# A change to a kernel

A Trainium2 kernel in Tile for eight cores. Each change is traced through the code before it is run; then its result is given, and at the end why.

## The inputs

From the reference program:

~~~python
kernel_name = 'mk_conv_seq_d1_conv_nhwc512_e2e14b'
_drawn_inputs = setup_float32
def setup_float32(seed: int = 0):
    np.random.seed(seed)
    _w = jnp.asarray
    def _rec_inputs():
        import jax
        import jax.numpy as jnp
        _gk = jax.random.key(0)
        x = 7.22e-05 + 1 * jax.random.normal(jax.random.fold_in(_gk, 1), (16, 32, 32, 512), jnp.float32)
        return x
    x = _rec_inputs()
    def _L0_conv_setup():
        import jax, jax.numpy as jnp
        import numpy as np
        GROUPS = 32
        EPS = 0.001
        def group_norm(x, gamma, beta):
            B, H, W, C = x.shape
            g = GROUPS
            xg = x.reshape(B, H, W, g, C // g)
            mean = jnp.mean(xg, axis=(1, 2, 4), keepdims=True)
            var = jnp.var(xg, axis=(1, 2, 4), keepdims=True)
            xn = (xg - mean) * jax.lax.rsqrt(var + EPS)
            xn = xn.reshape(B, H, W, C)
            return xn * gamma + beta
        key = jax.random.key(0)
        ks = jax.random.split(key, 8)
        B, H, W, C = (16, 32, 32, 512)
        s = C ** (-0.5)
        return {'x': jax.random.normal(ks[0], (B, H, W, C), jnp.float32), 'gamma': jnp.ones((C,), jnp.float32), 'beta': jnp.zeros((C,), jnp.float32), 'wq': jax.random.normal(ks[1], (C, C), jnp.float32) * s, 'bq': jnp.zeros((C,), jnp.float32), 'wk': jax.random.normal(ks[2], (C, C), jnp.float32) * s, 'bk': jnp.zeros((C,), jnp.float32), 'wv': jax.random.normal(ks[3], (C, C), jnp.float32) * s, 'bv': jnp.zeros((C,), jnp.float32), 'wp': jax.random.normal(ks[4], (C, C), jnp.float32) * s, 'bp': jnp.zeros((C,), jnp.float32), 'index': 0}
    _L0_conv_all = _L0_conv_setup()
    _L0_conv_in = {k: v for k, v in _L0_conv_all.items() if k in ('gamma', 'beta', 'wq', 'bq', 'wk', 'bk', 'wv', 'bv', 'wp', 'bp', )}
    del _L0_conv_all
    return {
        "x": x,
        "L0_conv_gamma": _L0_conv_in["gamma"],
        "L0_conv_beta": _L0_conv_in["beta"],
        "L0_conv_wq": _L0_conv_in["wq"],
        "L0_conv_bq": _L0_conv_in["bq"],
        "L0_conv_wk": _L0_conv_in["wk"],
        "L0_conv_bk": _L0_conv_in["bk"],
        "L0_conv_wv": _L0_conv_in["wv"],
        "L0_conv_bv": _L0_conv_in["bv"],
        "L0_conv_wp": _L0_conv_in["wp"],
        "L0_conv_bp": _L0_conv_in["bp"],
    }
def setup_float32(seed=0):
    import zlib
    import numpy as np
    out = dict(_drawn_inputs(seed))
    spreads = {'L0_conv_gamma': (1.0, 0.2),
     'L0_conv_beta': (0.0, 0.1),
     'L0_conv_bq': (0.0, 0.8),
     'L0_conv_bk': (0.0, 0.8),
     'L0_conv_bv': (0.0, 0.1),
     'L0_conv_bp': (0.0, 0.1)}
    factors = {}
    for name, (base, spread) in spreads.items():
        noise = np.random.default_rng([zlib.crc32(name.encode()), seed]).standard_normal(out[name].shape)
        drawn = base * np.exp(spread * noise) if base else spread * noise
        out[name] = jnp.asarray(drawn.astype(out[name].dtype))
    for name, factor in factors.items():
        out[name] = (out[name] * factor).astype(out[name].dtype)
    return out
def setup_inputs():
    return {k: jnp.asarray(v).astype(jnp.bfloat16) for k, v in setup_float32(0).items()}
~~~

## The kernel

This version passes the check below.

~~~python
import ml_dtypes
import numpy as np
import concourse.bass as bass
import concourse.tile as tile
from concourse import mybir
from concourse.libnrt import (
    PhysicalAddress,
    get_dma_mask_from_physical,
    logical_to_physical_core_id,
)
BF = mybir.dt.bfloat16
F32 = mybir.dt.float32
ACTF = mybir.ActivationFunctionType
OP = mybir.AluOpType
ENG = mybir.EngineType
N_CORES = 8
NB = 2
N = 1024
C = 512
KT = 4
NT = 8
EPS = 0.001
QB = 256
NQ = N // QB
HC = C // 2
PW = HC // 2 + 2
def input_shard_spec():
    row4 = (("core_a", "core_b"), None)
    return {
        "x": (("core_a", "core_b", "hbm"), None, None, None),
        "L0_conv_wq": row4,
        "L0_conv_wv": row4,
        "L0_conv_wk": ("hbm", None),
        "L0_conv_wp": (None, "hbm"),
        "L0_conv_bp": ("hbm",),
    }
def kernel(tc, ins, outs):
    nc = tc.nc
    x = ins["x"].rearrange("b h w c -> b (h w) c")
    out = outs[0].rearrange("b h w c -> b (h w) c")
    out_v = out.rearrange("(r b) (p j) c -> b p r j c", b=NB, j=NT)
    PE = nc.tensor
    V = nc.vector
    S = nc.scalar
    G = nc.gpsimd
    groups = [list(range(N_CORES))]
    scale = float(C) ** -0.5
    with (
        tc.tile_pool(name="const", bufs=1) as cp,
        tc.tile_pool(name="big", bufs=1) as bp,
        tc.tile_pool(name="recv", bufs=1) as rp,
        tc.tile_pool(name="work", bufs=2) as wk_,
        tc.tile_pool(name="small", bufs=2) as sp,
        tc.tile_pool(name="psA", bufs=3, space=bass.MemoryType.PSUM) as psA,
        tc.tile_pool(name="psT", bufs=2, space=bass.MemoryType.PSUM) as psT,
        tc.tile_pool(name="psO", bufs=2, space=bass.MemoryType.PSUM) as psO,
        tc.tile_pool(name="psS", bufs=1, space=bass.MemoryType.PSUM) as psS,
        tc.manual_schedule(engines={ENG.PE}),
    ):
        ident = cp.tile([128, 128], BF, name="ident")
        ident_f = cp.tile([128, 128], F32, name="ident_f")
        grpm = cp.tile([128, 128], F32, name="grpm")
        ident_d = nc.inline_tensor(np.eye(128).astype(ml_dtypes.bfloat16), name="ident_c")
        identf_d = nc.inline_tensor(np.eye(128, dtype=np.float32), name="identf_c")
        grp_d = nc.inline_tensor(
            np.kron(np.eye(8), np.full((16, 16), 1.0 / 16)).astype(np.float32), name="grp_c"
        )
        wq_sh = cp.tile([128, C], BF, name="wq_sh")
        wk_sh = cp.tile([128, 2, C], BF, name="wk_sh")
        wv_sh = cp.tile([128, C], BF, name="wv_sh")
        wp_sh = cp.tile([128, KT, HC], BF, name="wp_sh")
        x_sb = [bp.tile([128, NT, C], BF, name=f"x_sb{b}") for b in range(NB)]
        x_src = [x[b].rearrange("(p j) c -> p j c", j=NT) for b in range(NB)]
        nc.scalar.dma_start(ident[:], ident_d[:])
        nc.sync.dma_start(wk_sh[:], ins["L0_conv_wk"].rearrange("(i p) d -> p i d", p=128))
        nc.sync.dma_start(wq_sh[:], ins["L0_conv_wq"][:, :])
        for q in range(4):
            nc.sync.dma_start(x_sb[0][:, 2 * q : 2 * q + 2], x_src[0][:, 2 * q : 2 * q + 2])
        nc.sync.dma_start(wv_sh[:], ins["L0_conv_wv"][:, :])
        nc.sync.dma_start(wp_sh[:], ins["L0_conv_wp"].rearrange("(k p) d -> p k d", p=128))
        for q in range(2):
            nc.sync.dma_start(x_sb[1][:, 4 * q : 4 * q + 4], x_src[1][:, 4 * q : 4 * q + 4])
        vecs = {}
        for v, n in (("bq", KT), ("gamma", KT), ("beta", KT), ("bv", KT), ("bp", 2)):
            vecs[v] = cp.tile([128, n], BF, name=f"vec_{v}")
        nc.gpsimd.dma_start(vecs["bq"][:], ins["L0_conv_bq"].rearrange("(k p) -> p k", p=128))
        nc.gpsimd.dma_start(grpm[:], grp_d[:])
        for v in ("gamma", "beta", "bv", "bp"):
            nc.gpsimd.dma_start(vecs[v][:], ins[f"L0_conv_{v}"].rearrange("(k p) -> p k", p=128))
        nc.scalar.dma_start(ident_f[:], identf_d[:])
        ones_f = cp.tile([128, 1], F32, name="ones_f")
        V.memset(ones_f[:], 1.0)
        ones_b = cp.tile([128, 1], BF, name="ones_b")
        V.memset(ones_b[:], 1.0)
        negh = cp.tile([128, KT], F32, name="negh")
        V.memset(negh[:], -0.5)
        payA = cp.tile([128, PW], F32, name="payA")
        payM = cp.tile([128, PW], F32, name="payM")
        GA32 = cp.tile([128, N_CORES, PW], F32, name="GA")
        GM32 = cp.tile([128, N_CORES, PW], F32, name="GM")
        GA = GA32[:].rearrange("p r w -> p (r w)").bitcast(BF).rearrange("p (r w) -> p r w", r=N_CORES)
        GM = GM32[:].rearrange("p r w -> p (r w)").bitcast(BF).rearrange("p (r w) -> p r w", r=N_CORES)
        wqT = cp.tile([128, KT, 128], BF, name="wqT")
        wkT = cp.tile([128, KT, HC], BF, name="wkT")
        wvT = cp.tile([128, KT, 128], BF, name="wvT")
        def tr128(dst, src):
            pt = psA.tile([128, KT, 128], BF, name="pa")
            for k in range(KT):
                PE.transpose(pt[:, k], src[:, k * 128 : (k + 1) * 128], ident[:])
            S.copy(dst, pt[:])
        def product(pay, lT, r):
            pa = psA.tile([128, HC], F32, name="pa")
            for k in range(KT):
                PE.matmul(pa[:], lT[:, k], r[:, k], start=(k == 0), stop=(k == KT - 1))
            V.tensor_copy(pay[:, : HC // 2].bitcast(BF), pa[:])
        def vec_product(w, v):
            pu = psS.tile([128, 2], F32, name="pg")
            for i in range(2):
                for k in range(KT):
                    PE.matmul(
                        pu[:, i : i + 1], w[:, k, i * 128 : (i + 1) * 128],
                        v[:, k : k + 1], start=(k == 0), stop=(k == KT - 1),
                    )
            return pu
        for i in range(2):
            tr128(wkT[:, :, i * 128 : (i + 1) * 128], wk_sh[:, i])
        tr128(wqT[:], wq_sh[:])
        product(payA, wqT, wkT)
        pu = vec_product(wkT, vecs["bq"])
        V.tensor_copy(payA[:, HC // 2 :], pu[:])
        xT = [bp.tile([128, KT, N], BF, name=f"xT{b}") for b in range(NB)]
        xnT = [bp.tile([128, KT, N], BF, name=f"xnT{b}") for b in range(NB)]
        def transpose_x(b, q):
            pt = psT.tile([128, KT, 2, 128], BF, name="pt")
            for jj in range(2):
                for ct in range(KT):
                    PE.transpose(
                        pt[:, ct, jj], x_sb[b][:, 2 * q + jj, ct * 128 : (ct + 1) * 128], ident[:]
                    )
            S.copy(
                xT[b][:, :, q * 256 : (q + 1) * 256],
                pt[:].rearrange("p k j n -> p k (j n)"),
            )
        gram = psO.tile([128, KT, 128], F32, name="po")
        sums = psO.tile([128, KT], F32, name="po")
        for q in range(4):
            transpose_x(0, q)
            for j in (2 * q, 2 * q + 1):
                for ct in range(KT):
                    blk = x_sb[0][:, j, ct * 128 : (ct + 1) * 128]
                    PE.matmul(gram[:, ct], blk, blk, start=(j == 0 and ct == 0),
                              stop=(j == NT - 1), skip_group_check=True)
                    PE.matmul(sums[:, ct : ct + 1], blk, ones_b[:],
                              start=(j == 0 and ct == 0), stop=(j == NT - 1),
                              skip_group_check=True)
        me0 = sp.tile([128, 2, KT], F32, name="me")
        junk = sp.tile([128, 128], F32, name="junk", bufs=1)
        for ct in range(KT):
            V.scalar_tensor_tensor(
                junk[:], gram[:, ct], 1.0 / N, ident_f[:], OP.mult, OP.mult,
                accum_out=me0[:, 1, ct : ct + 1],
            )
        V.tensor_scalar(me0[:, 0], sums[:], 1.0 / N, None, OP.mult)
        gam_f = cp.tile([128, KT], F32, name="gam_f")
        bet_f = cp.tile([128, KT], F32, name="bet_f")
        def finish_norm(b, me):
            pg = psS.tile([128, 2, KT], F32, name="pg")
            PE.matmul(pg[:], grpm[:], me[:], start=True, stop=True)
            gm = sp.tile([128, 2, KT], F32, name="gm")
            V.tensor_copy(gm[:], pg[:])
            m2 = sp.tile([128, KT], F32, name="m2")
            V.tensor_tensor(m2[:], gm[:, 0], gm[:, 0], OP.mult)
            ve = sp.tile([128, KT], F32, name="ve")
            V.scalar_tensor_tensor(ve[:], gm[:, 1], EPS, m2[:], OP.add, OP.subtract)
            rs = sp.tile([128, KT], F32, name="rs")
            G.tensor_tensor(rs[:], ve[:], negh[:], OP.pow)
            sc = sp.tile([128, KT], F32, name="sc")
            V.tensor_tensor(sc[:], rs[:], gam_f[:], OP.mult)
            nb = sp.tile([128, KT], F32, name="nb")
            V.tensor_tensor(nb[:], gm[:, 0], sc[:], OP.mult)
            V.tensor_tensor(nb[:], bet_f[:], nb[:], OP.subtract)
            for ct in range(KT):
                V.tensor_scalar(
                    xnT[b][:, ct], xT[b][:, ct], sc[:, ct : ct + 1], nb[:, ct : ct + 1],
                    OP.mult, OP.add,
                )
        V.tensor_copy(gam_f[:], vecs["gamma"][:])
        V.tensor_copy(bet_f[:], vecs["beta"][:])
        finish_norm(0, me0)
        tr128(wvT[:], wv_sh[:])
        product(payM, wvT, wp_sh)
        pc = vec_product(wp_sh, vecs["bv"])
        bp_f = cp.tile([128, 2], F32, name="bp_f")
        V.tensor_copy(bp_f[:], vecs["bp"][:])
        V.tensor_tensor(payM[:, HC // 2 :], pc[:], bp_f[:], OP.add)
        with tc.collective(
            replica_groups=groups, shared_outs=[GA32[:], GM32[:]], sems=2,
            alternate_barrier_sems=True,
        ) as cc:
            incA = cc.remote_dma_broadcast_einops(
                GA32[:], payA[:], remote_sem=cc.sems[0], repeat="R p f -> S p R f"
            )
            incM = cc.remote_dma_broadcast_einops(
                GM32[:], payM[:], remote_sem=cc.sems[1], repeat="R p f -> S p R f"
            )
            cc.wait_inc(cc.sems[0], incA, acquire=[GA32[:]])
            cc.wait_inc(cc.sems[1], incM, acquire=[GM32[:]])
        for q in range(4):
            transpose_x(1, q)
        crow = cp.tile([128, C], F32, name="crow")
        def make_crow():
            cb = cp.tile([128, KT, 128], F32, name="cb")
            pcr = psA.tile([128, C], F32, name="pa")
            for ct in range(KT):
                src = GM32[:, ct // 2, HC // 2 + ct % 2 : HC // 2 + ct % 2 + 1]
                V.tensor_copy(cb[:, ct], src.broadcast_to([128, 128]))
            for ct in range(KT):
                PE.matmul(pcr[:, ct * 128 : (ct + 1) * 128], cb[:, ct], ident_f[:],
                          start=True, stop=True)
            V.tensor_copy(crow[:], pcr[:])
        def project_t(b):
            tT = wk_.tile([128, KT, N], BF, name="tT")
            for h in range(2):
                for ct in range(KT):
                    pa = psA.tile([128, 512], F32, name="pa")
                    for k in range(KT):
                        PE.matmul(
                            pa[:], GA[:, 2 * k + ct // 2, (ct % 2) * 128 : (ct % 2) * 128 + 128],
                            xnT[b][:, k, h * 512 : (h + 1) * 512],
                            start=(k == 0), stop=(k == KT - 1),
                        )
                    u = GA32[:, ct // 2, HC // 2 + ct % 2 : HC // 2 + ct % 2 + 1]
                    S.activation(
                        tT[:, ct, h * 512 : (h + 1) * 512], pa[:], ACTF.Identity, bias=u
                    )
            return tT
        def project_v(b):
            vv = wk_.tile([128, NT, C], BF, name="vv")
            for m in range(NT):
                pa = psA.tile([128, 512], F32, name="pa")
                for k in range(KT):
                    PE.matmul(
                        pa[:].rearrange("p (h c) -> p h c", h=2),
                        xnT[b][:, k, m * 128 : (m + 1) * 128],
                        GM[:, 2 * k : 2 * k + 2, :HC],
                        start=(k == 0), stop=(k == KT - 1),
                    )
                V.tensor_tensor(vv[:, m], pa[:], crow[:], OP.add)
            return vv
        l_all = cp.tile([128, NB * NT], F32, name="l_all")
        rl = cp.tile([128, NB * NT], F32, name="rl")
        def scores(b, q, tT):
            PT = wk_.tile([128, NT, QB], BF, name="PT", bufs=3)
            acc = wk_.tile([128, QB], F32, name="acc")
            for m in range(NT):
                pa = psA.tile([128, QB], F32, name="pa")
                for k in range(KT):
                    PE.matmul(
                        pa[:], xnT[b][:, k, m * 128 : (m + 1) * 128],
                        tT[:, k, q * QB : (q + 1) * QB],
                        start=(k == 0), stop=(k == KT - 1),
                    )
                S.activation(PT[:, m], pa[:], ACTF.Exp, scale=scale)
                if m == 1:
                    V.tensor_tensor(acc[:], PT[:, 0], PT[:, 1], OP.add)
                elif m > 1:
                    V.tensor_tensor(acc[:], acc[:], PT[:, m], OP.add)
            return PT, acc
        stages = {}
        def pv(b, q, i, PT, acc, vv, send, ch):
            j = q * 2 + i
            js, n = ch
            if i == 0:
                pl = psS.tile([128, 2], F32, name="pg")
                for ii in range(2):
                    PE.matmul(
                        pl[:, ii : ii + 1], acc[:, ii * 128 : (ii + 1) * 128], ones_f[:],
                        start=True, stop=True,
                    )
                V.tensor_copy(l_all[:, b * NT + j : b * NT + j + 2], pl[:])
                V.reciprocal(
                    rl[:, b * NT + j : b * NT + j + 2], l_all[:, b * NT + j : b * NT + j + 2]
                )
            if j == js:
                stages["t"] = wk_.tile([128, 2, C], BF, name="stage", bufs=3)
            stage = stages["t"]
            po = psO.tile([128, C], F32, name="po")
            for m in range(NT):
                PE.matmul(
                    po[:], PT[:, m, i * 128 : (i + 1) * 128], vv[:, m],
                    start=(m == 0), stop=(m == NT - 1),
                )
            V.scalar_tensor_tensor(
                stage[:, j - js], po[:], rl[:, b * NT + j : b * NT + j + 1], x_sb[b][:, j],
                OP.mult, OP.add,
            )
            if j == js + n - 1:
                send(js, n, stage)
        recv = [rp.tile([128, N_CORES - 1, 2, C], BF, name=f"recv{i}") for i in range(NT // 2)]
        def sender(cc, b, slot_of):
            def send(js, n, stage):
                ch = slot_of[js]
                dst = recv[js // 2]
                lo = js % 2
                for arm in tc.SwitchCoreId([ENG.Pool, ENG.SP], n=512):
                    rank = arm.logical % N_CORES
                    base = arm.logical - rank
                    root = PhysicalAddress.from_phys(
                        logical_to_physical_core_id(base, arm.node_id_4, trn_type="TRN2")
                    )
                    if rank == 0:
                        inc = 0
                        for r in range(1, N_CORES):
                            src = logical_to_physical_core_id(
                                base + r, arm.node_id_4, trn_type="TRN2"
                            )
                            inc += get_dma_mask_from_physical(src, root.phys).bit_count()
                        nc.sync.dma_start(out_v[b, :, 0, js : js + n], stage[:, :n])
                        cc.wait_entry_barrier(synchronizes=[])
                        cc.wait_inc(cc.sems[ch], inc, acquire=[dst[:, :, lo : lo + n]])
                        nc.sync.dma_start(out_v[b, :, 1:, js : js + n], dst[:, :, lo : lo + n])
                    else:
                        mask = get_dma_mask_from_physical(arm.pa.phys, root.phys)
                        cc.remote_dma(
                            dst[:, rank - 1, lo : lo + n], stage[:, :n], remote_sem=cc.sems[ch],
                            pid=root.pnc, routing_id=root.rid, dma_engine_mask=mask,
                        )
            return send
        def chunks(b):
            sizes = [2, 2, 2, 2] if b == 0 else [2, 2, 2, 1, 1]
            starts = np.cumsum([0] + sizes[:-1]).tolist()
            return {j: (s, n) for s, n in zip(starts, sizes) for j in range(s, s + n)}, {
                s: i for i, s in enumerate(starts)
            }
        tT = {0: project_t(0)}
        blocks = {}
        def sc(b, q):
            blocks[b, q] = scores(b, q, tT[b])
        sc(0, 0)
        make_crow()
        vv = {0: project_v(0)}
        me1 = sp.tile([128, 2, KT], F32, name="me")
        for ct in range(KT):
            st = sp.tile([128, 2, 6], F32, name="st")
            for h in range(2):
                V.bn_stats(st[:, h], xT[1][:, ct, h * 512 : (h + 1) * 512])
            mv = sp.tile([128, 2], F32, name="mv")
            V.bn_aggr(mv[:], st[:])
            V.tensor_copy(me1[:, 0, ct : ct + 1], mv[:, 0:1])
            V.scalar_tensor_tensor(
                me1[:, 1, ct : ct + 1], mv[:, 0:1], mv[:, 0:1], mv[:, 1:2], OP.mult, OP.add
            )
        for b in range(NB):
            ch_of, slot_of = chunks(b)
            with tc.collective(
                replica_groups=groups, shared_outs=[r[:] for r in recv], sems=len(slot_of),
                alternate_barrier_sems=True,
            ) as cc:
                send = sender(cc, b, slot_of)
                def out_tile(q, i):
                    PT, acc = blocks[b, q]
                    pv(b, q, i, PT, acc, vv[b], send, ch_of[2 * q + i])
                sc(b, 1)
                out_tile(0, 0)
                out_tile(0, 1)
                sc(b, 2)
                if b == 0:
                    finish_norm(1, me1)
                out_tile(1, 0)
                out_tile(1, 1)
                if b == 0:
                    sc(b, 3)
                    out_tile(2, 0)
                    out_tile(2, 1)
                    tT[1] = project_t(1)
                    out_tile(3, 0)
                    out_tile(3, 1)
                    sc(1, 0)
                    vv[1] = project_v(1)
                else:
                    out_tile(2, 0)
                    sc(b, 3)
                    out_tile(2, 1)
                    out_tile(3, 0)
                    out_tile(3, 1)
~~~

## The check

Each version is built for the chip and then run in the instruction-level simulator with its race detector on. The run must end, and the outputs must be finite and agree with the reference within bounds. A version can fail by a data race, a semaphore race, a deadlock, NaN or inf, wrong values, a read of memory that it has not written, or a refusal by the build. The simulator fills memory that was never written with NaN and refuses most reads of bytes that still belong to an earlier tile. Tile gives a tile its slot at its first write; tiles of one tag take their slots in the order in which the code first writes them, while other ready work may be reordered; a deadlock over slots is found when the kernel is built. The race detector takes semaphore waits and drains, with what follows from them, as order. Queue order serves between TensorE's matmuls and transposes, except in the row-tile case below; on another engine it does not order a compute instruction's write after an earlier compute instruction's read, whatever the distance. It also counts as data races, when nothing orders them, two engines on one PSUM bank and 32-partition quadrant, reads included; two matmuls from different row tiles of one tiling mode into one bank and quadrant; and two Pool instructions in which different Q7 cores both read or both write the same 16 partitions, the cores being counted from each operand's start partition. A wait on an engine's compute instruction covers its earlier compute instructions. Most reads of SBUF or PSUM bytes last written under another tensor's name are refused, padding included.

## Change 1, to the kernel above

~~~diff
--- before.py
+++ after.py
@@ -55,7 +55,7 @@
         tc.tile_pool(name="psT", bufs=2, space=bass.MemoryType.PSUM) as psT,
         tc.tile_pool(name="psO", bufs=2, space=bass.MemoryType.PSUM) as psO,
         tc.tile_pool(name="psS", bufs=1, space=bass.MemoryType.PSUM) as psS,
-        tc.manual_schedule(engines={ENG.PE}),
+        tc.manual_schedule(),
     ):
         ident = cp.tile([128, 128], BF, name="ident")
         ident_f = cp.tile([128, 128], F32, name="ident_f")
@@ -71,29 +71,34 @@
         wp_sh = cp.tile([128, KT, HC], BF, name="wp_sh")
         x_sb = [bp.tile([128, NT, C], BF, name=f"x_sb{b}") for b in range(NB)]
         x_src = [x[b].rearrange("(p j) c -> p j c", j=NT) for b in range(NB)]
+        warm = cp.tile([128, 512], BF, name="warm")
+        V.memset(warm[:], 0.0)
+        nc.sync.dma_start(wk_sh[:], ins["L0_conv_wk"].rearrange("(i p) d -> p i d", p=128))
         nc.scalar.dma_start(ident[:], ident_d[:])
-        nc.sync.dma_start(wk_sh[:], ins["L0_conv_wk"].rearrange("(i p) d -> p i d", p=128))
         nc.sync.dma_start(wq_sh[:], ins["L0_conv_wq"][:, :])
         for q in range(4):
             nc.sync.dma_start(x_sb[0][:, 2 * q : 2 * q + 2], x_src[0][:, 2 * q : 2 * q + 2])
-        nc.sync.dma_start(wv_sh[:], ins["L0_conv_wv"][:, :])
-        nc.sync.dma_start(wp_sh[:], ins["L0_conv_wp"].rearrange("(k p) d -> p k d", p=128))
-        for q in range(2):
-            nc.sync.dma_start(x_sb[1][:, 4 * q : 4 * q + 4], x_src[1][:, 4 * q : 4 * q + 4])
         vecs = {}
         for v, n in (("bq", KT), ("gamma", KT), ("beta", KT), ("bv", KT), ("bp", 2)):
             vecs[v] = cp.tile([128, n], BF, name=f"vec_{v}")
-        nc.gpsimd.dma_start(vecs["bq"][:], ins["L0_conv_bq"].rearrange("(k p) -> p k", p=128))
-        nc.gpsimd.dma_start(grpm[:], grp_d[:])
+        def load_vec(eng, v):
+            eng.dma_start(vecs[v][:], ins[f"L0_conv_{v}"].rearrange("(k p) -> p k", p=128))
+        load_vec(nc.gpsimd, "bq")
+        nc.sync.dma_start(wv_sh[:], ins["L0_conv_wv"][:, :])
+        nc.sync.dma_start(wp_sh[:], ins["L0_conv_wp"].rearrange("(k p) d -> p k d", p=128))
         for v in ("gamma", "beta", "bv", "bp"):
-            nc.gpsimd.dma_start(vecs[v][:], ins[f"L0_conv_{v}"].rearrange("(k p) -> p k", p=128))
-        nc.scalar.dma_start(ident_f[:], identf_d[:])
+            load_vec(nc.sync, v)
+        for q in range(2):
+            nc.sync.dma_start(x_sb[1][:, 4 * q : 4 * q + 4], x_src[1][:, 4 * q : 4 * q + 4])
         ones_f = cp.tile([128, 1], F32, name="ones_f")
         V.memset(ones_f[:], 1.0)
         ones_b = cp.tile([128, 1], BF, name="ones_b")
         V.memset(ones_b[:], 1.0)
         negh = cp.tile([128, KT], F32, name="negh")
         V.memset(negh[:], -0.5)
+        pw = psA.tile([128, 512], F32, name="pa")
+        for _ in range(7):
+            PE.matmul(pw[:], warm[:, :128], warm[:], start=True, stop=True)
         payA = cp.tile([128, PW], F32, name="payA")
         payM = cp.tile([128, PW], F32, name="payM")
         GA32 = cp.tile([128, N_CORES, PW], F32, name="GA")
@@ -112,9 +117,9 @@
             pa = psA.tile([128, HC], F32, name="pa")
             for k in range(KT):
                 PE.matmul(pa[:], lT[:, k], r[:, k], start=(k == 0), stop=(k == KT - 1))
-            V.tensor_copy(pay[:, : HC // 2].bitcast(BF), pa[:])
+            S.copy(pay[:, : HC // 2].bitcast(BF), pa[:])
         def vec_product(w, v):
-            pu = psS.tile([128, 2], F32, name="pg")
+            pu = psA.tile([128, 2], F32, name="pa")
             for i in range(2):
                 for k in range(KT):
                     PE.matmul(
@@ -125,44 +130,29 @@
         for i in range(2):
             tr128(wkT[:, :, i * 128 : (i + 1) * 128], wk_sh[:, i])
         tr128(wqT[:], wq_sh[:])
+        nc.scalar.dma_start(ident_f[:], identf_d[:])
+        nc.scalar.dma_start(grpm[:], grp_d[:])
         product(payA, wqT, wkT)
         pu = vec_product(wkT, vecs["bq"])
         V.tensor_copy(payA[:, HC // 2 :], pu[:])
         xT = [bp.tile([128, KT, N], BF, name=f"xT{b}") for b in range(NB)]
         xnT = [bp.tile([128, KT, N], BF, name=f"xnT{b}") for b in range(NB)]
-        def transpose_x(b, q):
+        def transpose_x(b, q, eng):
             pt = psT.tile([128, KT, 2, 128], BF, name="pt")
             for jj in range(2):
                 for ct in range(KT):
                     PE.transpose(
                         pt[:, ct, jj], x_sb[b][:, 2 * q + jj, ct * 128 : (ct + 1) * 128], ident[:]
                     )
-            S.copy(
-                xT[b][:, :, q * 256 : (q + 1) * 256],
-                pt[:].rearrange("p k j n -> p k (j n)"),
-            )
-        gram = psO.tile([128, KT, 128], F32, name="po")
-        sums = psO.tile([128, KT], F32, name="po")
-        for q in range(4):
-            transpose_x(0, q)
-            for j in (2 * q, 2 * q + 1):
-                for ct in range(KT):
-                    blk = x_sb[0][:, j, ct * 128 : (ct + 1) * 128]
-                    PE.matmul(gram[:, ct], blk, blk, start=(j == 0 and ct == 0),
-                              stop=(j == NT - 1), skip_group_check=True)
-                    PE.matmul(sums[:, ct : ct + 1], blk, ones_b[:],
-                              start=(j == 0 and ct == 0), stop=(j == NT - 1),
-                              skip_group_check=True)
-        me0 = sp.tile([128, 2, KT], F32, name="me")
-        junk = sp.tile([128, 128], F32, name="junk", bufs=1)
-        for ct in range(KT):
-            V.scalar_tensor_tensor(
-                junk[:], gram[:, ct], 1.0 / N, ident_f[:], OP.mult, OP.mult,
-                accum_out=me0[:, 1, ct : ct + 1],
-            )
-        V.tensor_scalar(me0[:, 0], sums[:], 1.0 / N, None, OP.mult)
+            src = pt[:].rearrange("p k j n -> p k (j n)")
+            dst = xT[b][:, :, q * 256 : (q + 1) * 256]
+            if eng is S:
+                S.copy(dst, src)
+            else:
+                V.tensor_copy(dst, src)
         gam_f = cp.tile([128, KT], F32, name="gam_f")
         bet_f = cp.tile([128, KT], F32, name="bet_f")
+        bp_f = cp.tile([128, 2], F32, name="bp_f")
         def finish_norm(b, me):
             pg = psS.tile([128, 2, KT], F32, name="pg")
             PE.matmul(pg[:], grpm[:], me[:], start=True, stop=True)
@@ -172,27 +162,20 @@
             V.tensor_tensor(m2[:], gm[:, 0], gm[:, 0], OP.mult)
             ve = sp.tile([128, KT], F32, name="ve")
             V.scalar_tensor_tensor(ve[:], gm[:, 1], EPS, m2[:], OP.add, OP.subtract)
+            mg = sp.tile([128, KT], F32, name="mg")
+            V.tensor_tensor(mg[:], gm[:, 0], gam_f[:], OP.mult)
             rs = sp.tile([128, KT], F32, name="rs")
             G.tensor_tensor(rs[:], ve[:], negh[:], OP.pow)
+            nb = sp.tile([128, KT], F32, name="nb")
+            V.tensor_tensor(nb[:], mg[:], rs[:], OP.mult)
             sc = sp.tile([128, KT], F32, name="sc")
             V.tensor_tensor(sc[:], rs[:], gam_f[:], OP.mult)
-            nb = sp.tile([128, KT], F32, name="nb")
-            V.tensor_tensor(nb[:], gm[:, 0], sc[:], OP.mult)
             V.tensor_tensor(nb[:], bet_f[:], nb[:], OP.subtract)
             for ct in range(KT):
                 V.tensor_scalar(
                     xnT[b][:, ct], xT[b][:, ct], sc[:, ct : ct + 1], nb[:, ct : ct + 1],
                     OP.mult, OP.add,
                 )
-        V.tensor_copy(gam_f[:], vecs["gamma"][:])
-        V.tensor_copy(bet_f[:], vecs["beta"][:])
-        finish_norm(0, me0)
-        tr128(wvT[:], wv_sh[:])
-        product(payM, wvT, wp_sh)
-        pc = vec_product(wp_sh, vecs["bv"])
-        bp_f = cp.tile([128, 2], F32, name="bp_f")
-        V.tensor_copy(bp_f[:], vecs["bp"][:])
-        V.tensor_tensor(payM[:, HC // 2 :], pc[:], bp_f[:], OP.add)
         with tc.collective(
             replica_groups=groups, shared_outs=[GA32[:], GM32[:]], sems=2,
             alternate_barrier_sems=True,
@@ -200,13 +183,41 @@
             incA = cc.remote_dma_broadcast_einops(
                 GA32[:], payA[:], remote_sem=cc.sems[0], repeat="R p f -> S p R f"
             )
+            gram = psO.tile([128, KT, 128], F32, name="po")
+            sums = psO.tile([128, KT], F32, name="po")
+            for q in range(4):
+                transpose_x(0, q, S if q % 2 == 0 else V)
+                for j in (2 * q, 2 * q + 1):
+                    for ct in range(KT):
+                        blk = x_sb[0][:, j, ct * 128 : (ct + 1) * 128]
+                        PE.matmul(gram[:, ct], blk, blk, start=(j == 0 and ct == 0),
+                                  stop=(j == NT - 1), skip_group_check=True)
+                        PE.matmul(sums[:, ct : ct + 1], blk, ones_b[:],
+                                  start=(j == 0 and ct == 0), stop=(j == NT - 1),
+                                  skip_group_check=True)
+            me0 = sp.tile([128, 2, KT], F32, name="me")
+            junk = sp.tile([128, 128], F32, name="junk", bufs=2)
+            V.tensor_scalar(me0[:, 0], sums[:], 1.0 / N, None, OP.mult)
+            for ct in range(KT):
+                V.scalar_tensor_tensor(
+                    junk[:], gram[:, ct], 1.0 / N, ident_f[:], OP.mult, OP.mult,
+                    accum_out=me0[:, 1, ct : ct + 1],
+                )
+            tr128(wvT[:], wv_sh[:])
+            product(payM, wvT, wp_sh)
+            pc = vec_product(wp_sh, vecs["bv"])
+            V.tensor_copy(gam_f[:], vecs["gamma"][:])
+            V.tensor_copy(bet_f[:], vecs["beta"][:])
+            finish_norm(0, me0)
+            V.tensor_copy(bp_f[:], vecs["bp"][:])
+            V.tensor_tensor(payM[:, HC // 2 :], pc[:], bp_f[:], OP.add)
             incM = cc.remote_dma_broadcast_einops(
                 GM32[:], payM[:], remote_sem=cc.sems[1], repeat="R p f -> S p R f"
             )
             cc.wait_inc(cc.sems[0], incA, acquire=[GA32[:]])
             cc.wait_inc(cc.sems[1], incM, acquire=[GM32[:]])
         for q in range(4):
-            transpose_x(1, q)
+            transpose_x(1, q, S)
         crow = cp.tile([128, C], F32, name="crow")
         def make_crow():
             cb = cp.tile([128, KT, 128], F32, name="cb")
@@ -249,59 +260,66 @@
             return vv
         l_all = cp.tile([128, NB * NT], F32, name="l_all")
         rl = cp.tile([128, NB * NT], F32, name="rl")
-        def scores(b, q, tT):
-            PT = wk_.tile([128, NT, QB], BF, name="PT", bufs=3)
+        def scores(b, j0, n, tT):
+            w = n * 128
+            PT = wk_.tile([128, NT, QB], BF, name="PT")
             acc = wk_.tile([128, QB], F32, name="acc")
             for m in range(NT):
                 pa = psA.tile([128, QB], F32, name="pa")
                 for k in range(KT):
                     PE.matmul(
-                        pa[:], xnT[b][:, k, m * 128 : (m + 1) * 128],
-                        tT[:, k, q * QB : (q + 1) * QB],
+                        pa[:, :w], xnT[b][:, k, m * 128 : (m + 1) * 128],
+                        tT[:, k, j0 * 128 : j0 * 128 + w],
                         start=(k == 0), stop=(k == KT - 1),
                     )
-                S.activation(PT[:, m], pa[:], ACTF.Exp, scale=scale)
+                S.activation(PT[:, m, :w], pa[:, :w], ACTF.Exp, scale=scale)
                 if m == 1:
-                    V.tensor_tensor(acc[:], PT[:, 0], PT[:, 1], OP.add)
+                    V.tensor_tensor(acc[:, :w], PT[:, 0, :w], PT[:, 1, :w], OP.add)
                 elif m > 1:
-                    V.tensor_tensor(acc[:], acc[:], PT[:, m], OP.add)
+                    V.tensor_tensor(acc[:, :w], acc[:, :w], PT[:, m, :w], OP.add)
             return PT, acc
-        stages = {}
-        def pv(b, q, i, PT, acc, vv, send, ch):
-            j = q * 2 + i
-            js, n = ch
-            if i == 0:
-                pl = psS.tile([128, 2], F32, name="pg")
-                for ii in range(2):
-                    PE.matmul(
-                        pl[:, ii : ii + 1], acc[:, ii * 128 : (ii + 1) * 128], ones_f[:],
-                        start=True, stop=True,
-                    )
-                V.tensor_copy(l_all[:, b * NT + j : b * NT + j + 2], pl[:])
-                V.reciprocal(
-                    rl[:, b * NT + j : b * NT + j + 2], l_all[:, b * NT + j : b * NT + j + 2]
+        def row_sums(b, j0, n, acc):
+            pl = psS.tile([128, 2], F32, name="pg")
+            for ii in range(n):
+                PE.matmul(
+                    pl[:, ii : ii + 1], acc[:, ii * 128 : (ii + 1) * 128], ones_f[:],
+                    start=True, stop=True,
                 )
-            if j == js:
-                stages["t"] = wk_.tile([128, 2, C], BF, name="stage", bufs=3)
-            stage = stages["t"]
-            po = psO.tile([128, C], F32, name="po")
-            for m in range(NT):
-                PE.matmul(
-                    po[:], PT[:, m, i * 128 : (i + 1) * 128], vv[:, m],
-                    start=(m == 0), stop=(m == NT - 1),
-                )
-            V.scalar_tensor_tensor(
-                stage[:, j - js], po[:], rl[:, b * NT + j : b * NT + j + 1], x_sb[b][:, j],
-                OP.mult, OP.add,
-            )
-            if j == js + n - 1:
-                send(js, n, stage)
+            c0 = b * NT + j0
+            V.tensor_copy(l_all[:, c0 : c0 + n], pl[:, :n])
+            V.reciprocal(rl[:, c0 : c0 + n], l_all[:, c0 : c0 + n])
+        def block(b, j0, n, parts, send, extra=None):
+            PT, acc = scores(b, j0, n, tT[b])
+            stage = wk_.tile([128, 2, C], BF, name="stage", bufs=3)
+            for i in range(n):
+                j = j0 + i
+                cw = C // parts
+                for c0 in range(0, C, cw):
+                    po = psO.tile([128, C], F32, name="po")
+                    for m in range(NT):
+                        PE.matmul(
+                            po[:, :cw], PT[:, m, i * 128 : (i + 1) * 128], vv[b][:, m, c0 : c0 + cw],
+                            start=(m == 0), stop=(m == NT - 1),
+                        )
+                    if i == 0 and c0 == 0:
+                        row_sums(b, j0, n, acc)
+                    V.scalar_tensor_tensor(
+                        stage[:, i, c0 : c0 + cw], po[:, :cw], rl[:, b * NT + j : b * NT + j + 1],
+                        x_sb[b][:, j, c0 : c0 + cw], OP.mult, OP.add,
+                    )
+                    if parts > 1:
+                        send(j0, n, c0, c0 + cw, stage)
+            if extra is not None:
+                extra()
+            if parts == 1:
+                send(j0, n, 0, C, stage)
         recv = [rp.tile([128, N_CORES - 1, 2, C], BF, name=f"recv{i}") for i in range(NT // 2)]
-        def sender(cc, b, slot_of):
-            def send(js, n, stage):
-                ch = slot_of[js]
+        def sender(cc, b):
+            slot = iter(range(len(cc.sems)))
+            def send(js, n, c0, c1, stage):
+                sem = cc.sems[next(slot)]
+                lo = js % 2
                 dst = recv[js // 2]
-                lo = js % 2
                 for arm in tc.SwitchCoreId([ENG.Pool, ENG.SP], n=512):
                     rank = arm.logical % N_CORES
                     base = arm.logical - rank
@@ -315,32 +333,29 @@
                                 base + r, arm.node_id_4, trn_type="TRN2"
                             )
                             inc += get_dma_mask_from_physical(src, root.phys).bit_count()
-                        nc.sync.dma_start(out_v[b, :, 0, js : js + n], stage[:, :n])
+                        nc.sync.dma_start(out_v[b, :, 0, js : js + n, c0:c1], stage[:, :n, c0:c1])
                         cc.wait_entry_barrier(synchronizes=[])
-                        cc.wait_inc(cc.sems[ch], inc, acquire=[dst[:, :, lo : lo + n]])
-                        nc.sync.dma_start(out_v[b, :, 1:, js : js + n], dst[:, :, lo : lo + n])
+                        got = dst[:, :, lo : lo + n, c0:c1]
+                        cc.wait_inc(sem, inc, acquire=[got])
+                        if n == 1:
+                            got, to = dst[:, :, lo, c0:c1], out_v[b, :, 1:, js, c0:c1]
+                        else:
+                            to = out_v[b, :, 1:, js : js + n]
+                        nc.sync.dma_start(to, got)
                     else:
                         mask = get_dma_mask_from_physical(arm.pa.phys, root.phys)
                         cc.remote_dma(
-                            dst[:, rank - 1, lo : lo + n], stage[:, :n], remote_sem=cc.sems[ch],
-                            pid=root.pnc, routing_id=root.rid, dma_engine_mask=mask,
+                            dst[:, rank - 1, lo : lo + n, c0:c1], stage[:, :n, c0:c1],
+                            remote_sem=sem, pid=root.pnc, routing_id=root.rid,
+                            dma_engine_mask=mask,
                         )
             return send
-        def chunks(b):
-            sizes = [2, 2, 2, 2] if b == 0 else [2, 2, 2, 1, 1]
-            starts = np.cumsum([0] + sizes[:-1]).tolist()
-            return {j: (s, n) for s, n in zip(starts, sizes) for j in range(s, s + n)}, {
-                s: i for i, s in enumerate(starts)
-            }
-        tT = {0: project_t(0)}
-        blocks = {}
-        def sc(b, q):
-            blocks[b, q] = scores(b, q, tT[b])
-        sc(0, 0)
+        tT, vv = {}, {}
+        tT[0] = project_t(0)
         make_crow()
-        vv = {0: project_v(0)}
+        vv[0] = project_v(0)
         me1 = sp.tile([128, 2, KT], F32, name="me")
-        for ct in range(KT):
+        def stats1(ct):
             st = sp.tile([128, 2, 6], F32, name="st")
             for h in range(2):
                 V.bn_stats(st[:, h], xT[1][:, ct, h * 512 : (h + 1) * 512])
@@ -350,36 +365,29 @@
             V.scalar_tensor_tensor(
                 me1[:, 1, ct : ct + 1], mv[:, 0:1], mv[:, 0:1], mv[:, 1:2], OP.mult, OP.add
             )
-        for b in range(NB):
-            ch_of, slot_of = chunks(b)
-            with tc.collective(
-                replica_groups=groups, shared_outs=[r[:] for r in recv], sems=len(slot_of),
-                alternate_barrier_sems=True,
-            ) as cc:
-                send = sender(cc, b, slot_of)
-                def out_tile(q, i):
-                    PT, acc = blocks[b, q]
-                    pv(b, q, i, PT, acc, vv[b], send, ch_of[2 * q + i])
-                sc(b, 1)
-                out_tile(0, 0)
-                out_tile(0, 1)
-                sc(b, 2)
-                if b == 0:
+        def extra0(q):
+            def go():
+                if q < 2:
+                    stats1(2 * q)
+                    stats1(2 * q + 1)
+                elif q == 2:
                     finish_norm(1, me1)
-                out_tile(1, 0)
-                out_tile(1, 1)
-                if b == 0:
-                    sc(b, 3)
-                    out_tile(2, 0)
-                    out_tile(2, 1)
-                    tT[1] = project_t(1)
-                    out_tile(3, 0)
-                    out_tile(3, 1)
-                    sc(1, 0)
-                    vv[1] = project_v(1)
-                else:
-                    out_tile(2, 0)
-                    sc(b, 3)
-                    out_tile(2, 1)
-                    out_tile(3, 0)
-                    out_tile(3, 1)
+            return go
+        with tc.collective(
+            replica_groups=groups, shared_outs=[r[:] for r in recv], sems=4,
+            alternate_barrier_sems=True,
+        ) as cc:
+            send = sender(cc, 0)
+            for q in range(4):
+                block(0, 2 * q, 2, 1, send, extra0(q))
+        tT[1] = project_t(1)
+        vv[1] = project_v(1)
+        with tc.collective(
+            replica_groups=groups, shared_outs=[r[:] for r in recv], sems=6,
+            alternate_barrier_sems=True,
+        ) as cc:
+            send = sender(cc, 1)
+            for q in range(3):
+                block(1, 2 * q, 2, 1, send)
+            block(1, 6, 1, 1, send)
+            block(1, 7, 1, 2, send)
~~~

### Trace

1. The hunks in order.
 - `tc.manual_schedule()` replaces the PE-only form.
 - `warm` and its memset are added, and the loads are reordered: one vector stays on the Pool queue, the others go to SP.
 - `pw` (tag `pa`) takes seven matmuls.
 - `product` evacuates with `S.copy`; `vec_product` moves to tag `pa`.
 - The `ident_f` and `grpm` loads move behind `tr128`, and `grpm`'s goes to the ACT queue.
 - `transpose_x` gains an engine argument.
 - `finish_norm` gains `mg` and a new order.
 - Gram, the batch 0 norm and `payM` move inside the first collective.
 - `scores`/`pv` become `scores`/`row_sums`/`block`, and `PT` drops from three bufs to two.
 - `sender` takes column ranges and draws semaphores from an iterator (4, then 6).
 - The batch loop becomes two explicit collectives.

2. Loads and first readers. `wk_sh`, `ident` and `wq_sh` are loaded before `tr128`. `ident_f` is first read in the junk loop and `grpm` in `finish_norm`; both loads stand above, behind `tr128(wqT[:], wq_sh[:])`. `gamma`, `beta`, `bv` and `bp` are loaded on SP before use. `warm` is wholly set by `V.memset(warm[:], 0.0)`, 512 bf16. The warm matmul has a 128-column stationary operand, 512 moving columns and 512 fp32 out: one bank exactly. `pw` is never read, so its slot frees after the seventh matmul. No reader precedes its writer.

3. PSUM banks: 3 + 2 + 2 + 1 = 8, unchanged. `pu` and `pc` now use `pa`. `pc` stays live across `finish_norm(0, me0)`, whose `pg` is in `psS`. Does a later `pa` tile need that slot before `payM` reads `pc`? The sequence is `tr128(wvT)`, the product's `pa`, `pc`, then the add into `payM`; the next `pa` is `project_t`'s. Three slots cover it. In `pu`, column 1's start flag clears bits but not the finished data of column 0, as the Trainium skill's PSUM page states for `first_mm`.

4. `S.copy(pay[:, : HC // 2].bitcast(BF), pa[:])` writes 128 fp32 words viewed as 256 bf16 into SBUF, matching `pa`'s 256 columns. For a bf16 copy like this one, narrow output is restricted only in PSUM. `V.tensor_copy(payA[:, HC // 2 :], pu[:])` fills words 128 and 129, so all 130 are written before the broadcast, and `payM` is filled likewise. `V.tensor_copy(dst, src)` from `pt` reads bf16 PSUM, legal on VectorE. `pt` is 4·2·128·2 = 2048 bytes, one bank, so odd and even `q` put V and ACT on different banks.

5. Gram. `start` is true only at j = 0, ct = 0, which clears the bank once; ct = 1..3 then find clear bits and overwrite. j = 1..7 accumulate. `sums` has its own `po` bank with the same pattern. V's reads of both follow the last matmuls by tracked dependencies.

6. Norm. `mg` = mean·gamma, `nb` = mg·rs, then beta − nb: algebraically the old value. `gam_f` and `bet_f` are copied before `finish_norm(0, me0)`. `me0[:, 0]` and all four columns of `me0[:, 1]` are written. `rs` comes from Pool over 128 partitions of SBUF only, each core on its own 16.

7. Can full program order deadlock in the first collective? The Pool sequence is broadcast A, pow for batch 0, broadcast M, waits. Broadcast A needs `payA` and peers' entry, neither of which depends on later local work. The pow needs gram, which needs no collective data. `incM` needs `payM`, written above it. Each core reaches the waits having issued both broadcasts. The cycle would need something earlier waiting on something later; none appears.

8. Slots in `block`. For q = 0, `PT` slot 0 and `acc` slot 0 are written, then read by the PV matmuls and by `row_sums`. q = 1 takes slot 1; q = 2 waits for q = 0's readers, already issued. Two bufs suffice because scores no longer run ahead. `po` alternates two slots, each read by V before the third. For `stage` with three bufs, the fourth waits on the first one's sends, also earlier in code. `pl` and batch 1's `pg` share one slot, each evacuated at once. `tT` and `vv` have two slots for two batches.

9. Narrow blocks. For (6, 1) and (7, 1), w = 128: exp writes `PT[:, m, :128]`, the sum uses `acc[:, :128]`, PV reads i = 0 only, and `row_sums` writes and reads one column. For the two-part case, `po[:, :256]` is written in full and read in full. `row_sums` runs once, at c0 = 0, before V uses `rl`; c0 = 256 reuses `rl`. The first half's send reads columns 0–255 while V writes 256–511: disjoint bytes. No stale PSUM or SBUF column is read.

10. Semaphores. `sem = cc.sems[next(slot)]` sits outside the arm loop, so every arm of one send shares an index. Batch 0: 0..3, four sends. Batch 1: three wide, one for row 6, two halves of row 7, hence 0..5, six sends. Within one collective each wait has its own semaphore, so no increment of its other sends meets it. `inc` sums the same mask bit counts that the senders use.

11. Shapes. For n = 2, `got` is [128, 7, 2, 512], `to` the same. For n = 1, `got` is [128, 7, cw] and `out_v[b, :, 1:, js, c0:c1]` is p, r, c. Row 6 writes `recv[3]` row 0; row 7 writes row 1, columns 0–255 and 256–511. The output union is complete and never double-written.

12. Cross-core order in the output phases. Rank 0 may block at send 0 or 1 before `finish_norm(1, me1)` uses Pool in q = 2; peers' first two sends need only entry and their own compute, so they arrive. `stats1` fills me1's columns 0, 1 at q = 0 and 2, 3 at q = 1, before that norm. Did the old scheme's barrier reuse rest on something removed? A core leaves the first collective only after receiving from all, so all have passed that entry barrier before the third can use its semaphores. How the builder places entry signals is not printed. `recv` reuse is guarded by `shared_outs` and the entry wait before each remote write.

13. Space: `warm` adds 1 KiB, `junk` 512 bytes, `mg` 64 bytes, while `PT` loses 4 KiB. The sum shrinks.

14. Weighing: no fault follows from the printed lines. The riskiest new access is the half-row send of `stage` while V writes the other half, closed by the disjoint range `c0 : c0 + cw` and one semaphore per send. The remaining doubt is full program order on Pool and SP around the collectives, whose waits all point to earlier work. The forecast is that this version should pass.

Verdict before the run: it passes the check (chance of passing: 82 in 100).

### Result

The version passed the check.

## Why change 1 passed

A near version deadlocked:

~~~text
concourse.bass_interp.DeadlockException: Deadlock detected!
Tile pg_360 (needed by I-361, InstMatmult from kernel.py::158) is waiting for a slot of tag 'pg' (without tag= or offset=, a tile's tag is its name) of pool 'psS' (bufs=1); all of that tag's slots are held by pg_349.
If the tiles on a line above must be live at the same time, raise bufs= for their tag or give some of them another tag.
Core 0, ins I-363, InstTensorCopy from kernel.py::160 deadlocked waiting for instruction I-361, InstMatmult from kernel.py::158 to complete in instruction I-363
[cut]
~~~

From that version to this one:

~~~diff
--- before.py
+++ after.py
@@ -120,5 +120,5 @@
             S.copy(pay[:, : HC // 2].bitcast(BF), pa[:])
         def vec_product(w, v):
-            pu = psS.tile([128, 2], F32, name="pg")
+            pu = psA.tile([128, 2], F32, name="pa")
             for i in range(2):
                 for k in range(KT):
~~~

The place that could most easily have broken is `pc = vec_product(wp_sh, vecs["bv"])`. The change now runs `finish_norm(0, me0)` between that line and `V.tensor_tensor(payM[:, HC // 2 :], pc[:], bp_f[:], OP.add)`, so `pc` stays live across it. The line that keeps this right is `pu = psA.tile([128, 2], F32, name="pa")`: `pc` sits in a three-slot tag, and no further `pa` tile is first written before the add.

The near version had `pu = psS.tile([128, 2], F32, name="pg")`, and `psS` has one slot. There `pg_349` can only be `pc`: the one earlier `pg` tile, `pu`, is already read by `V.tensor_copy(payA[:, HC // 2 :], pu[:])`. `pg_360`, needed by matmul I-361, fits `PE.matmul(pg[:], grpm[:], me[:], ...)`, and I-363 fits `V.tensor_copy(gm[:], pg[:])`, which waits on I-361. The add that would release `pc` stands later on the Vector engine, and `tc.manual_schedule()` keeps code order. The cycle closes while building, so no program results.

The kernel before the change also used `pg` here, but there `finish_norm(0, me0)` preceded `pc`, and only `bp_f`'s copy stood before the add.

The rule, from the message and the stated slot order: where `tc.manual_schedule()` keeps code order, a one-slot tag needs its tile's last reader ahead, on its engine, of whatever waits for the next tile.

The trace in hindsight. The forecast was right, and step 3 decided it: it asks whether a later `pa` tile needs the slot before `payM` reads `pc`, and its sequence recounts correctly against three slots. It does not spell out the one-slot cycle, and step 14 names the half-row send as riskiest instead.

Step 7 is false in "broadcast M, waits" as a Pool sequence: `cc.wait_inc` by default executes nothing and holds no engine.

Step 12 is false in "A core leaves the first collective only after receiving from all": later reads and writes of `GA32` and `GM32` wait for the counts, the leaving itself does not. Where its "Rank 0 may block at send 0 or 1" means the counts, at those sends only SP's store of `got` waits for them; they do not hold Pool there. Its entry-signal remark rested on unprinted placement.

The pass settles step 14's doubt about program order around the collectives for this run in the simulator; the chip was not run.

To carry over. When a change fixes program order and moves work between a PSUM tile's production and its last read, list the tiles of the same tag first written in that gap and compare them with the tag's `bufs`.
